# A change to a kernel

A Trainium2 kernel in raw Bass. Each change is traced through the code before it is run; then its result is given, and at the end why.

## The kernel

This version passes the check below. Parts that the changes do not touch are left out, as marked.

~~~python
from contextlib import ExitStack
import concourse.bass as bass
from concourse import mybir
F32 = mybir.dt.float32
F16 = mybir.dt.float16
BF16 = mybir.dt.bfloat16
ACT = mybir.ActivationFunctionType
ALU = mybir.AluOpType
AX = mybir.AxisListType
B, HW, C = 16, 16, 128
NPOS = HW * HW
TOK = B * NPOS
TILE = 512
IPT = TILE // NPOS
NT = TOK // TILE
PAIRS = NT // 2
QT = TILE // 128
DIM = 64
NE, HID = 8, 512
MC = HID // 128
TAPS = 9
PAD = HW + 2
STEPS = NPOS - 1
DT = 1.0 / STEPS
WSCALE = 256.0
NB = 2 * MC + 1
LN_CONV, LN_TOK = 1e-6, 1e-5
def build(nc, x, wkq, wv, wr, bkq, bv, br, wg, w1, b1, w2, b2, ck, cb, r1, r2, r3, rb, ident, iota, sel_e, sel_r, out):
    ctx = ExitStack()
    with ctx:
        def sb(name, shape, dt=F32):
            return ctx.enter_context(nc.sbuf_tensor(name, shape, dt))
        def sem(name):
            return ctx.enter_context(nc.semaphore(name))
        X = sb("X", [128, TOK])
        N = sb("N", [128, TOK])
        XT = sb("XT", [128, 2, QT, 128])
        ONES = sb("ONES", [128, 128])
        ID = sb("ID", [128, 128])
        D = sb("D", [128, 2, TILE])
        SQ = sb("SQ", [128, 2, TILE])
        SD = sb("SD", [128, 2, TILE])
        WKQ = sb("WKQ", [128, 128])
        WV = sb("WV", [128, DIM])
        WR = sb("WR", [DIM, 128])
        BKQ = sb("BKQ", [128, 1])
        BV = sb("BV", [DIM, 1])
        BR = sb("BR", [128, 1])
        KQ = sb("KQ", [128, 2, TILE])
        V = sb("V", [DIM, 2, TILE])
        TK = sb("TK", [128, 2, QT, 128])
        NM = sb("NM", [DIM, 2, 2 * IPT])
        SE = sb("SE", [DIM, 2, 2 * IPT])
        RP = sb("RP", [DIM, 2, IPT])
        GD = sb("GD", [DIM, 2, IPT, 128])
        OT = sb("OT", [DIM, 2, TILE])
        WG = sb("WG", [128, 128])
        LG = sb("LG", [128, 2, TILE])
        GP = sb("GP", [128, NT * QT, NE])
        GA = sb("GA", [128, NT * QT, NE])
        GO = sb("GO", [128, NT * QT, NE])
        GQ = sb("GQ", [128, NT * QT, NE])
        GR = sb("GR", [128, 8, NT * QT])
        IOTA = sb("IOTA", [128, NE])
        SS = sb("SS", [128, 2, QT, NE])
        ST = sb("ST", [NE, TOK])
        EPS = sb("EPS", [128, 2])
        SELE = sb("SELE", [NE, NE, 128])
        W1 = sb("W1", [128, NE, HID])
        B1 = sb("B1", [128, NE, MC])
        W2 = sb("W2", [128, NE, MC, 128])
        B2 = sb("B2", [NE, 128])
        G = sb("G", [128, 2, MC, TILE])
        CK = sb("CK", [128, TAPS, 128])
        CB = sb("CB", [128, 1])
        NP = sb("NP", [128, B, PAD, PAD])
        RH1, RL1 = sb("RH1", [128, MC, 128], F16), sb("RL1", [128, MC, 128], F16)
        RH2, RL2 = sb("RH2", [128, MC, MC, 128], F16), sb("RL2", [128, MC, MC, 128], F16)
        RH3, RL3 = sb("RH3", [128, MC, 128], F16), sb("RL3", [128, MC, 128], F16)
        RB = sb("RB", [NB, 5, 128])
        RBP = sb("RBP", [NB, 2, 128], BF16)
        BI = sb("BI", [128, 128], BF16)
        SELR = sb("SELR", [128, 3 * MC * B + B])
        SR = sb("SR", [128, 3 * MC * B + B], BF16)
        Z = sb("Z", [128, 2, B], F16)
        ZF = sb("ZF", [128, B])
        Y = sb("Y", [128, B])
        YA = sb("YA", [128, B])
        HA, HB = sb("HA", [128, MC, 2, B], F16), sb("HB", [128, MC, 2, B], F16)
        HAF, HBF = sb("HAF", [128, MC, B]), sb("HBF", [128, MC, B])
        HR = sb("HR", [128, MC, B])
        RW = G[:, :, :, :].rearrange("p a m n -> p (a m n)")
        R1F, R2F, R3F = RW[:, 0:512], RW[:, 512:2560], RW[:, 2560:3072]
        YS = N[:, :].rearrange("p (b s) -> p b s", b=B)
        PS = [ctx.enter_context(nc.psum_tensor(f"PS{i}", [128, 512], F32)) for i in range(8)]
        PA, PB = PS[0:2], PS[2:4]
# ... lines 97 to 103 left out
        ln_sd, ln_rec, ln_out = sem("ln_sd"), sem("ln_rec"), sem("ln_out")
# ... lines 105 to 110 left out
        np_zero, cv_y, cv_x = sem("np_zero"), sem("cv_y"), sem("cv_x")
        rk_split = sem("rk_split")
        rk_w, rk_z1, rk_zf, rk_z2, rk_y, rk_ya, rk_ys = (sem("rk_" + k) for k in ("w", "z1", "zf", "z2", "y", "ya", "ys"))
        rk_u, rk_a1, rk_af, rk_a2 = (sem("rk_" + k) for k in ("u", "a1", "af", "a2"))
        rk_v, rk_r, rk_b1, rk_bf, rk_b2, rk_k = (sem("rk_" + k) for k in ("v", "r", "b1", "bf", "b2", "k"))
        o_s, o_tr, o_c = sem("o_s"), sem("o_tr"), sem("o_c")
        o_out = [sem("o_out0"), sem("o_out1")]
        block = ctx.enter_context(nc.Block())
        def tile(i, par):
            return bass.ts(2 * i + par, TILE)
        def xblocks(dram, i, par):
            return dram[bass.ts(2 * i + par, TILE), :].rearrange("(q p) c -> p q c", p=128)
        WEIGHTS = [(ID[:, :], ident), (WKQ[:, :], wkq), (WV[:, :], wv), (WR[:, :], wr), (BKQ[:, :], bkq),
                   (BV[:, :], bv), (BR[:, :], br), (WG[:, 0:NE], wg), (B1[:, :, :], b1), (B2[:, :], b2),
                   (CB[:, :], cb), (IOTA[:, :], iota), (SELE[:, :, :], sel_e), (SELR[:, :], sel_r),
                   (RB[:, 0, :], rb), (W1[:, :, :], w1), (W2[:, :, :, :], w2), (R1F, r1), (R2F, r2), (R3F, r3)]
# ... lines 127 to 147 left out
        def _(gp):
            nc.gpsimd.memset(WG[:, :], 0.0).then_inc(ck_zero, 1)
            nc.gpsimd.memset(CK[:, :, :], 0.0).then_inc(ck_zero, 1)
            nc.gpsimd.memset(NP[:, :, :, :], 0.0).then_inc(np_zero, 1)
            gp.wait_ge(rk_y, 1)
            nc.gpsimd.tensor_copy(YS[:, :, 0], Y[:, :]).then_inc(rk_ys, 1)
            with gp.Fori(0, STEPS) as s:
                gp.wait_ge(rk_y, s + 2)
                nc.gpsimd.tensor_copy(YS[:, :, bass.ds(s + 1, 1)], Y[:, :].unsqueeze(2)).then_inc(rk_ys, 1)
        @block.tensor
        def _(pe):
            mm = nc.tensor.matmul
            def layer_norm(p):
                with pe.Fori(0, PAIRS) as i:
                    for par in range(2):
                        if p == 0:
                            pe.wait_ge(x_c, 2 * i + par + 1)
                        mm(PA[par][:, :], ONES[:, :], X[:, tile(i, par)], start=True, stop=True).then_inc(ln_mean, 1)
                    for par in range(2):
                        pe.wait_ge(ln_sq, NT * p + 2 * i + par + 1)
                        mm(PB[par][:, :], ONES[:, :], SQ[:, par], start=True, stop=True).then_inc(ln_var, 1)
# ... lines 169 to 176 left out
            pe.wait_ge(x_c, NT)
            layer_norm(0)
            with pe.Fori(0, PAIRS) as i:
                for par in range(2):
                    pe.wait_ge(ln_out, 2 * i + par + 1)
                    if par == 0:
                        pe.wait_ge(ln_sd, NT)
# ... lines 184 to 208 left out
            with pe.Fori(0, PAIRS) as i:
                for par in range(2):
                    pe.wait_ge(ln_out, NT + 2 * i + par + 1)
                    if par == 0:
                        pe.wait_ge(ln_sd, 2 * NT)
                    mm(PA[par][:, :], WG[:, :], N[:, tile(i, par)], start=True, stop=True).then_inc(g_l, 1)
                for par in range(2):
                    pe.wait_ge(g_lc, 2 * i + par + 1)
# ... lines 217 to 227 left out
            PH, PSC, PACC = PS[0:4], PS[4:6], PS[6]
# ... lines 229 to 231 left out
                def down(e):
                    for m in range(MC):
                        pe.wait_ge(mo_d, t * (NE * MC) + e * MC + m + 1)
                        mm(PACC[:, :], W2[:, e, m], G[:, e % 2, m], start=False,
                           stop=(e == NE - 1 and m == MC - 1)).then_inc(mo_w, 1)
# ... lines 237 to 259 left out
            FIRST = X[:, :].rearrange("p (b s) -> p b s", b=B)[:, :, 0]
# ... lines 261 to 263 left out
            PU, PV, PK = PS[4:6], PS[6:8], PS[0]
            S1, S2, S3 = SR[:, 0:64], SR[:, 64:192], SR[:, 192:208]
            def bias_u():
                for h in range(2):
                    mm(PU[h][:, 0:2 * B], BI[:, :], S1[:, bass.ts(h, 2 * B)], start=True, stop=False)
            pe.wait_ge(rk_w, 1)
            pe.wait_ge(cv_x, NT)
            bias_u()
            with pe.Fori(0, STEPS) as s:
                for j in range(4):
                    def half(h):
                        return 8 * s + 2 * j + h + 1
                    pe.wait_ge(rk_z1, 4 * s + j + 1)
                    for m in range(MC):
                        o = PU[m // 2][:, bass.ts(m % 2, B)]
                        mm(o, RH1[:, m], Z[:, 0], start=False, stop=False)
                        mm(o, RL1[:, m], Z[:, 0], start=False, stop=False)
                    pe.wait_ge(rk_z2, 4 * s + j + 1)
                    for m in range(MC):
                        t = mm(PU[m // 2][:, bass.ts(m % 2, B)], RH1[:, m], Z[:, 1], start=False, stop=(m % 2 == 1))
                        if m % 2:
                            t.then_inc(rk_u, 1)
                    for h in range(2):
                        mm(PV[h][:, 0:4 * B], BI[:, :], S2[:, bass.ts(h, 4 * B)], start=True, stop=False)
                    for kh in range(2):
                        pe.wait_ge(rk_a1, half(kh))
                        for m in range(MC):
                            for k in (2 * kh, 2 * kh + 1):
                                mm(PV[m // 2][:, 2 * B * (m % 2):2 * B * (m % 2) + B], RL2[:, k, m], HA[:, k, 0],
                                   start=False, stop=False)
                    pe.wait_ge(rk_a2, half(1))
                    for k in range(2):
                        for m in range(MC):
                            mm(PV[m // 2][:, bass.ts(m % 2, 2 * B)], RH2[:, k, m], HA[:, k], start=False, stop=False)
                    for m in range(MC):
                        for k in (2, 3):
                            t = mm(PV[m // 2][:, bass.ts(m % 2, 2 * B)], RH2[:, k, m], HA[:, k], start=False,
                                   stop=(m % 2 == 1 and k == 3))
                        if m % 2:
                            t.then_inc(rk_v, 1)
                    mm(PK[:, 0:B], BI[:, :], S3, start=True, stop=False)
                    bias_u()
                    for kh in range(2):
                        pe.wait_ge(rk_b1, half(kh))
                        for k in (2 * kh, 2 * kh + 1):
                            mm(PK[:, 0:B], RH3[:, k], HB[:, k, 0], start=False, stop=False)
                            mm(PK[:, 0:B], RL3[:, k], HB[:, k, 0], start=False, stop=False)
                    pe.wait_ge(rk_b2, half(1))
                    for k in range(MC):
                        t = mm(PK[:, 0:B], RH3[:, k], HB[:, k, 1], start=False, stop=(k == MC - 1))
                    t.then_inc(rk_k, 1)
            for h in range(2):
                mm(PU[h][:, 0:2 * B], BI[:, :], S1[:, bass.ts(h, 2 * B)], start=False, stop=True)
            with pe.Fori(0, PAIRS) as i:
                for par in range(2):
                    pe.wait_ge(o_s, 2 * i + par + 1)
                    for q in range(QT):
                        t = nc.tensor.transpose(PS[2 + par][:, bass.ts(q, 128)], SQ[:, par, bass.ts(q, 128)], ID[:, :])
# ... lines 322 to 324 left out
        def _(act):
            A = nc.scalar.activation
            def layer_norm(p, eps):
                with act.Fori(0, PAIRS) as i:
                    for par in range(2):
                        act.wait_ge(ln_dev, NT * p + 2 * i + par + 1)
                        A(SQ[:, par], D[:, par], ACT.Square).then_inc(ln_sq, 1)
                    for par in range(2):
                        act.wait_ge(ln_var, NT * p + 2 * i + par + 1)
                        A(SD[:, par], PB[par][:, :], ACT.Sqrt, bias=EPS[:, eps:eps + 1]).then_inc(ln_sd, 1)
# ... lines 335 to 340 left out
            with act.Fori(0, PAIRS) as i:
# ... lines 342 to 371 left out
            act.wait_ge(rk_w, 1)
# ... lines 373 to 385 left out
            PU = PS[4:6]
            with act.Fori(0, STEPS) as s:
                for j in range(4):
                    for h in range(2):
                        act.wait_ge(rk_u, 8 * s + 2 * j + h + 1)
                        src = PU[h][:, 0:2 * B].rearrange("p (m b) -> p m b", m=2)
                        A(HA[:, 2 * h:2 * h + 2, 0], src, ACT.Tanh, scale=1.0 / WSCALE).then_inc(rk_a1, 1)
                        A(HAF[:, 2 * h:2 * h + 2], src, ACT.Tanh, scale=1.0 / WSCALE).then_inc(rk_af, 1)
                    for h in range(2):
                        act.wait_ge(rk_r, 8 * s + 2 * j + h + 1)
                        src = HR[:, 2 * h:2 * h + 2]
                        A(HB[:, 2 * h:2 * h + 2, 0], src, ACT.Tanh, scale=1.0 / WSCALE).then_inc(rk_b1, 1)
                        A(HBF[:, 2 * h:2 * h + 2], src, ACT.Tanh, scale=1.0 / WSCALE).then_inc(rk_bf, 1)
            with act.Fori(0, PAIRS) as i:
                for par in range(2):
                    act.wait_ge(o_tr, 2 * i + par + 1)
                    if par == 0:
                        act.wait_ge(o_out[0], 16 * i)
                        act.wait_ge(o_out[1], 16 * i)
                    nc.scalar.copy(XT[:, par].rearrange("p q c -> p (q c)"), PS[2 + par][:, :]).then_inc(o_c, 1)
        @block.vector
        def _(dve):
            v = nc.vector
            TT, TS, STT = v.tensor_tensor, v.tensor_scalar, v.scalar_tensor_tensor
            def layer_norm(p):
                with dve.Fori(0, PAIRS) as i:
                    for par in range(2):
                        dve.wait_ge(ln_mean, NT * p + 2 * i + par + 1)
                        TT(D[:, par], X[:, tile(i, par)], PA[par][:, :], ALU.subtract).then_inc(ln_dev, 1)
                    for par in range(2):
                        dve.wait_ge(ln_sd, NT * p + 2 * i + par + 1)
                        v.reciprocal(SD[:, par], SD[:, par]).then_inc(ln_rec, 1)
                    for par in range(2):
                        dve.wait_ge(ln_rec, NT * p + 2 * i + par + 1)
                        if p == 2:
                            dst = NP[:, bass.ts(2 * i + par, IPT), 1:HW + 1, 1:HW + 1]
                            TT(dst, D[:, par].rearrange("p (b y x) -> p b y x", b=IPT, y=HW),
                               SD[:, par].rearrange("p (b y x) -> p b y x", b=IPT, y=HW), ALU.mult).then_inc(ln_out, 1)
                        else:
                            TT(N[:, tile(i, par)], D[:, par], SD[:, par], ALU.mult).then_inc(ln_out, 1)
                    dve.wait_ge(ln_out, NT * p + 2 * i + 2)
            v.memset(EPS[:, 0:1], LN_CONV)
            v.memset(EPS[:, 1:2], LN_TOK)
            v.memset(BI[:, :], 0.0)
# ... lines 430 to 433 left out
            PARTS = [(RH1, RL1, R1F, "p m n -> p (m n)"), (RH2, RL2, R2F, "p k m n -> p (k m n)"),
                     (RH3, RL3, R3F, "p m n -> p (m n)")]
            for hi, _lo, src, flat in PARTS:
                TS(hi[:].rearrange(flat), src, WSCALE, None, ALU.mult).then_inc(rk_split, 1)
            dve.wait_ge(rk_split, 3)
            for hi, lo, src, flat in PARTS:
                STT(lo[:].rearrange(flat), src, WSCALE, hi[:].rearrange(flat), ALU.mult, ALU.subtract).then_inc(rk_split, 1)
            v.tensor_copy(SR[:, :], SELR[:, :]).then_inc(rk_split, 1)
            TS(RB[:, 1], RB[:, 0], WSCALE, None, ALU.mult).then_inc(rk_split, 1)
            dve.wait_ge(rk_split, 8)
            v.tensor_copy(BI[0:NB, :], RB[:, 1]).then_inc(rk_split, 1)
            dve.wait_ge(rk_split, 9)
            TT(RB[:, 2], RB[:, 1], BI[0:NB, :], ALU.subtract).then_inc(rk_split, 1)
            dve.wait_ge(rk_split, 10)
            v.tensor_copy(RBP[:, 0], RB[:, 2]).then_inc(rk_split, 1)
            dve.wait_ge(rk_split, 11)
            v.tensor_copy(BI[32:32 + NB, :], RBP[:, 0])
            TT(RB[:, 3], RB[:, 2], RBP[:, 0], ALU.subtract).then_inc(rk_split, 1)
            dve.wait_ge(rk_split, 12)
            v.tensor_copy(BI[64:64 + NB, :], RB[:, 3]).then_inc(rk_w, 1)
# ... lines 454 to 484 left out
            def link(ins):
                links[0] += 1
                ins.then_inc(g_v, 1)
                dve.wait_ge(g_v, links[0])
            ALL = [128, NT * QT, NE]
            def wide(k):
                return GR[:, k].unsqueeze(2).to_broadcast(ALL)
            IO = IOTA[:, :].unsqueeze(1).to_broadcast(ALL)
# ... lines 493 to 535 left out
            FIRST = X[:, :].rearrange("p (b s) -> p b s", b=B)[:, :, 0]
# ... lines 537 to 541 left out
            TT(Z[:, 0], D[:, 0, 0:B], SD[:, 0, 0:B], ALU.mult).then_inc(rk_z1, 1)
            TT(Y[:, :], D[:, 0, 0:B], SD[:, 0, 0:B], ALU.mult).then_inc(rk_y, 1)
            dve.wait_ge(rk_y, 1)
            dve.wait_ge(rk_z1, 1)
            TT(Z[:, 1], Y[:, :], Z[:, 0], ALU.subtract).then_inc(rk_z2, 1)
            STAGE = [DT / 2, DT / 2, DT]
            WEIGHT = [DT / 6, DT / 3, DT / 3, DT / 6]
            PV, PK = PS[6:8], PS[0][:, 0:B]
            with dve.Fori(0, STEPS) as s:
                for j in range(4):
                    for h in range(2):
                        dve.wait_ge(rk_af, 8 * s + 2 * j + h + 1)
                        sl = slice(2 * h, 2 * h + 2)
                        TT(HA[:, sl, 1], HAF[:, sl], HA[:, sl, 0], ALU.subtract).then_inc(rk_a2, 1)
                    for h in range(2):
                        dve.wait_ge(rk_v, 8 * s + 2 * j + h + 1)
                        v.tensor_reduce(HR[:, 2 * h:2 * h + 2], PV[h][:, 0:4 * B].rearrange("p (m c b) -> p m b c", m=2, c=2),
                                        AX.X, ALU.add).then_inc(rk_r, 1)
                    for h in range(2):
                        dve.wait_ge(rk_bf, 8 * s + 2 * j + h + 1)
                        sl = slice(2 * h, 2 * h + 2)
                        TT(HB[:, sl, 1], HBF[:, sl], HB[:, sl, 0], ALU.subtract).then_inc(rk_b2, 1)
                    dve.wait_ge(rk_k, 4 * s + j + 1)
                    if j < 3:
                        STT(Z[:, 0], PK, STAGE[j] / WSCALE, Y[:, :], ALU.mult, ALU.add).then_inc(rk_z1, 1)
                        STT(ZF[:, :], PK, STAGE[j] / WSCALE, Y[:, :], ALU.mult, ALU.add).then_inc(rk_zf, 1)
                        dve.wait_ge(rk_zf, 3 * s + j + 1)
                        TT(Z[:, 1], ZF[:, :], Z[:, 0], ALU.subtract).then_inc(rk_z2, 1)
                        if j:
                            dve.wait_ge(rk_ya, 3 * s + j)
                        STT(YA[:, :], PK, WEIGHT[j] / WSCALE, (YA if j else Y)[:, :], ALU.mult, ALU.add).then_inc(rk_ya, 1)
                    else:
                        dve.wait_ge(rk_ya, 3 * s + 3)
                        STT(Z[:, 0], PK, WEIGHT[3] / WSCALE, YA[:, :], ALU.mult, ALU.add).then_inc(rk_z1, 1)
                        dve.wait_ge(rk_ys, s + 1)
                        STT(Y[:, :], PK, WEIGHT[3] / WSCALE, YA[:, :], ALU.mult, ALU.add).then_inc(rk_y, 1)
                        dve.wait_ge(rk_y, s + 2)
                        TT(Z[:, 1], Y[:, :], Z[:, 0], ALU.subtract).then_inc(rk_z2, 1)
# ... lines 580 to 584 left out
def kernel(**inputs):
# ... lines 586 to 590 left out
    sel_r = np.zeros((128, 3 * MC * B + B), np.float32)
    for part in range(3):
        for m in range(MC):
            sel_r[32 * part + m, m * B:(m + 1) * B] = 1
            sel_r[32 * part + MC + m, MC * B + 2 * m * B:MC * B + (2 * m + 1) * B] = 1
        sel_r[32 * part + 2 * MC, 3 * MC * B:] = 1
    sel_e = np.zeros((NE, NE, 128), np.float32)
    for e in range(NE):
        sel_e[e, e] = 1
    arrays = {
# ... lines 601 to 614 left out
        "rb": np.concatenate([f["L1_ffn_b1"].reshape(MC, 128), f["L1_ffn_b2"].reshape(MC, 128), f["L1_ffn_b3"][None]]),
        "ident": np.eye(128, dtype=np.float32),
        "iota": np.tile(np.arange(NE, dtype=np.float32), (128, 1)),
        "sel_e": sel_e, "sel_r": sel_r,
# ... lines 619 to 621 left out
    for name, a in arrays.items():
        feed[f"in_{name}"] = t(a)
        args.append(nc.dram_tensor(f"in_{name}", a.shape, mybir.dt.from_np(a.dtype), kind="ExternalInput").ap())
    args.append(nc.dram_tensor("out", (TOK, C), F32, kind="ExternalOutput").ap())
# ... lines 626 to 629 left out
~~~

## The check

Each version is built for the chip and then run in the instruction-level simulator with its race detector on. The run must end, and the outputs must be finite and agree with the reference within bounds. A version can fail by a data race, a semaphore race, a deadlock, NaN or inf, wrong values, a read of memory that it has not written, or a refusal by the build. The simulator fills memory that was never written with NaN and refuses most reads of bytes that still belong to an earlier tile. The race detector takes semaphore waits and drains, with what follows from them, as order. Queue order serves between TensorE's matmuls and transposes, except in the row-tile case below; on another engine it does not order a compute instruction's write after an earlier compute instruction's read, whatever the distance. It also counts as data races, when nothing orders them, two engines on one PSUM bank and 32-partition quadrant, reads included; two matmuls from different row tiles of one tiling mode into one bank and quadrant; and two Pool instructions in which different Q7 cores both read or both write the same 16 partitions, the cores being counted from each operand's start partition. A wait on an engine's compute instruction covers its earlier compute instructions. Most reads of SBUF or PSUM bytes last written under another tensor's name are refused, padding included.

## Change 1, to the kernel above

~~~diff
--- before.py
+++ after.py
@@ -22,10 +22,12 @@
 PAD = HW + 2
 STEPS = NPOS - 1
 DT = 1.0 / STEPS
-WSCALE = 256.0
-NB = 2 * MC + 1
+SCALE_V = 2.0 ** 8
+SCALE_U = 2.0 ** 16
+COEF = (DT / 2, DT, DT / 6)
+COEF_OF = (0, 0, 1, 2)
 LN_CONV, LN_TOK = 1e-6, 1e-5
-def build(nc, x, wkq, wv, wr, bkq, bv, br, wg, w1, b1, w2, b2, ck, cb, r1, r2, r3, rb, ident, iota, sel_e, sel_r, out):
+def build(nc, x, wkq, wv, wr, bkq, bv, br, wg, w1, b1, w2, b2, ck, cb, r1, r2, r3, r3n, rb1, rb2, rb3, ident, iota, sel_e, out):
     ctx = ExitStack()
     with ctx:
         def sb(name, shape, dt=F32):
@@ -46,16 +48,16 @@
         BKQ = sb("BKQ", [128, 1])
         BV = sb("BV", [DIM, 1])
         BR = sb("BR", [128, 1])
-        KQ = sb("KQ", [128, 2, TILE])
+        KQ = D
         V = sb("V", [DIM, 2, TILE])
-        TK = sb("TK", [128, 2, QT, 128])
+        TK = SQ[:, :, :].rearrange("p a (q c) -> p a q c", q=QT)
         NM = sb("NM", [DIM, 2, 2 * IPT])
         SE = sb("SE", [DIM, 2, 2 * IPT])
         RP = sb("RP", [DIM, 2, IPT])
         GD = sb("GD", [DIM, 2, IPT, 128])
-        OT = sb("OT", [DIM, 2, TILE])
+        OT = SD[0:DIM, :, :]
         WG = sb("WG", [128, 128])
-        LG = sb("LG", [128, 2, TILE])
+        LG = SQ
         GP = sb("GP", [128, NT * QT, NE])
         GA = sb("GA", [128, NT * QT, NE])
         GO = sb("GO", [128, NT * QT, NE])
@@ -74,25 +76,34 @@
         CK = sb("CK", [128, TAPS, 128])
         CB = sb("CB", [128, 1])
         NP = sb("NP", [128, B, PAD, PAD])
-        RH1, RL1 = sb("RH1", [128, MC, 128], F16), sb("RL1", [128, MC, 128], F16)
         RH2, RL2 = sb("RH2", [128, MC, MC, 128], F16), sb("RL2", [128, MC, MC, 128], F16)
         RH3, RL3 = sb("RH3", [128, MC, 128], F16), sb("RL3", [128, MC, 128], F16)
-        RB = sb("RB", [NB, 5, 128])
-        RBP = sb("RBP", [NB, 2, 128], BF16)
-        BI = sb("BI", [128, 128], BF16)
-        SELR = sb("SELR", [128, 3 * MC * B + B])
-        SR = sb("SR", [128, 3 * MC * B + B], BF16)
-        Z = sb("Z", [128, 2, B], F16)
-        ZF = sb("ZF", [128, B])
+        RHU = sb("RHU", [128, 3, MC, MC, 128], F16)
+        RLU = sb("RLU", [128, 3, MC, MC, 128], F16)
+        IDU, IDV = sb("IDU", [128, 128], BF16), sb("IDV", [128, 128], BF16)
+        RB1, RB2 = sb("RB1", [128, MC]), sb("RB2", [128, MC])
+        RB3, RB3D = sb("RB3", [128, 1]), sb("RB3D", [128, 1])
+        G0 = sb("G0", [128, MC])
+        CW = sb("CW", [128, MC, B])
+        CI = sb("CI", [128, 4, MC, 2, B], F16)
+        R1K = sb("R1K", [128, HID])
+        UI = sb("UI", [128, MC, 2, B], F16)
+        AI = sb("AI", [128, MC, 2, B], F16)
+        US = sb("US", [128, MC * B])
+        DA = sb("DA", [128, MC * B])
+        AS = sb("AS", [128, MC * B])
         Y = sb("Y", [128, B])
-        YA = sb("YA", [128, B])
+        YD = sb("YD", [128, B])
         HA, HB = sb("HA", [128, MC, 2, B], F16), sb("HB", [128, MC, 2, B], F16)
-        HAF, HBF = sb("HAF", [128, MC, B]), sb("HBF", [128, MC, B])
-        HR = sb("HR", [128, MC, B])
+        FA = sb("FA", [128, MC, B])
+        FB = sb("FB", [128, 4, MC, B])
+        HS, HT, HQ = (sb(n, [128, MC, B]) for n in ("HS", "HT", "HQ"))
+        HSS = sb("HSS", [128, MC, 2, B], F16)
         RW = G[:, :, :, :].rearrange("p a m n -> p (a m n)")
-        R1F, R2F, R3F = RW[:, 0:512], RW[:, 512:2560], RW[:, 2560:3072]
+        R1F, R2F, R3F, R3N = RW[:, 0:512], RW[:, 512:2560], RW[:, 2560:3072], RW[:, 3072:3584]
         YS = N[:, :].rearrange("p (b s) -> p b s", b=B)
-        PS = [ctx.enter_context(nc.psum_tensor(f"PS{i}", [128, 512], F32)) for i in range(8)]
+        PSUM = ctx.enter_context(nc.psum_tensor("PSUM", [128, 8, 512], F32))
+        PS = [PSUM[:, i] for i in range(8)]
         PA, PB = PS[0:2], PS[2:4]
         w_in = sem("w_in")
         x_in = [sem("x_in0"), sem("x_in1")]
@@ -109,10 +120,10 @@
         g_ss, g_st, g_sc = sem("g_ss"), sem("g_st"), sem("g_sc")
         mo_h, mo_g, mo_s, mo_d, mo_w, mo_acc, mo_x = (sem("mo_" + k) for k in ("h", "g", "s", "d", "w", "acc", "x"))
         np_zero, cv_y, cv_x = sem("np_zero"), sem("cv_y"), sem("cv_x")
-        rk_split = sem("rk_split")
-        rk_w, rk_z1, rk_zf, rk_z2, rk_y, rk_ya, rk_ys = (sem("rk_" + k) for k in ("w", "z1", "zf", "z2", "y", "ya", "ys"))
-        rk_u, rk_a1, rk_af, rk_a2 = (sem("rk_" + k) for k in ("u", "a1", "af", "a2"))
-        rk_v, rk_r, rk_b1, rk_bf, rk_b2, rk_k = (sem("rk_" + k) for k in ("v", "r", "b1", "bf", "b2", "k"))
+        rk_split, rk_13, rk_w = sem("rk_split"), sem("rk_13"), sem("rk_w")
+        rk_p, rk_r, rk_hi, rk_f, rk_lo = (sem("rk_" + k) for k in ("p", "r", "hi", "f", "lo"))
+        rk_ui, rk_ai, rk_us, rk_da, rk_as, rk_u0 = (sem("rk_" + k) for k in ("ui", "ai", "us", "da", "as", "u0"))
+        rk_hr, rk_hs, rk_hq, rk_k, rk_yd, rk_y, rk_ys = (sem("rk_" + k) for k in ("hr", "hs", "hq", "k", "yd", "y", "ys"))
         o_s, o_tr, o_c = sem("o_s"), sem("o_tr"), sem("o_c")
         o_out = [sem("o_out0"), sem("o_out1")]
         block = ctx.enter_context(nc.Block())
@@ -122,8 +133,10 @@
             return dram[bass.ts(2 * i + par, TILE), :].rearrange("(q p) c -> p q c", p=128)
         WEIGHTS = [(ID[:, :], ident), (WKQ[:, :], wkq), (WV[:, :], wv), (WR[:, :], wr), (BKQ[:, :], bkq),
                    (BV[:, :], bv), (BR[:, :], br), (WG[:, 0:NE], wg), (B1[:, :, :], b1), (B2[:, :], b2),
-                   (CB[:, :], cb), (IOTA[:, :], iota), (SELE[:, :, :], sel_e), (SELR[:, :], sel_r),
-                   (RB[:, 0, :], rb), (W1[:, :, :], w1), (W2[:, :, :, :], w2), (R1F, r1), (R2F, r2), (R3F, r3)]
+                   (CB[:, :], cb), (IOTA[:, :], iota), (SELE[:, :, :], sel_e), (RB1[:, :], rb1), (RB2[:, :], rb2),
+                   (RB3[:, :], rb3), (W1[:, :, :], w1), (W2[:, :, :, :], w2), (R1F, r1), (R2F, r2), (R3F, r3), (R3N, r3n)]
+        def count(s, j, layer, h):
+            return 16 * s + 4 * j + 2 * layer + h + 1
         @block.sync
         def _(sp):
             for par in range(2):
@@ -151,9 +164,25 @@
             nc.gpsimd.memset(NP[:, :, :, :], 0.0).then_inc(np_zero, 1)
             gp.wait_ge(rk_y, 1)
             nc.gpsimd.tensor_copy(YS[:, :, 0], Y[:, :]).then_inc(rk_ys, 1)
-            with gp.Fori(0, STEPS) as s:
-                gp.wait_ge(rk_y, s + 2)
-                nc.gpsimd.tensor_copy(YS[:, :, bass.ds(s + 1, 1)], Y[:, :].unsqueeze(2)).then_inc(rk_ys, 1)
+            g = nc.gpsimd
+            def stage_sum(s):
+                gp.wait_ge(rk_f, count(s, 3, 1, 1))
+                g.tensor_tensor(HS[:, :, :], FB[:, 0], FB[:, 3], ALU.add).then_inc(rk_hr, 1)
+                g.tensor_tensor(HT[:, :, :], FB[:, 1], FB[:, 2], ALU.add).then_inc(rk_hr, 1)
+                gp.wait_ge(rk_hr, 2 * s + 2)
+                g.tensor_tensor(HS[:, :, :], HS[:, :, :], HT[:, :, :], ALU.add).then_inc(rk_hq, 1)
+                gp.wait_ge(rk_hq, 3 * s + 1)
+                g.tensor_tensor(HQ[:, :, :], HS[:, :, :], HT[:, :, :], ALU.add).then_inc(rk_hq, 1)
+                g.tensor_tensor(HSS[:, :, 0], HS[:, :, :], HT[:, :, :], ALU.add).then_inc(rk_hq, 1)
+                gp.wait_ge(rk_hq, 3 * s + 3)
+                g.tensor_tensor(HSS[:, :, 1], HQ[:, :, :], HSS[:, :, 0], ALU.subtract).then_inc(rk_hs, 1)
+            stage_sum(0)
+            with gp.Fori(1, STEPS) as s:
+                gp.wait_ge(rk_y, s + 1)
+                g.tensor_copy(YS[:, :, bass.ds(s, 1)], Y[:, :].unsqueeze(2)).then_inc(rk_ys, 1)
+                stage_sum(s)
+            gp.wait_ge(rk_y, STEPS + 1)
+            g.tensor_copy(YS[:, :, STEPS], Y[:, :]).then_inc(rk_ys, 1)
         @block.tensor
         def _(pe):
             mm = nc.tensor.matmul
@@ -174,13 +203,19 @@
                     for q in range(QT):
                         t = nc.tensor.transpose(PA[par][:, bass.ts(q, 128)], XT[:, par, q], ID[:, :])
                     t.then_inc(x_tr, 1)
+            for k in range(MC):
+                mm(PS[4 + k], R3N[:, bass.ts(k, 128)], R1F, start=True, stop=True)
             pe.wait_ge(x_c, NT)
+            for m in range(MC):
+                t = mm(PA[0][:, m:m + 1], R1F[:, bass.ts(m, 128)], RB3[:, :], start=(m == 0), stop=(m == MC - 1))
+            t.then_inc(rk_13, 1)
+            pe.wait_ge(rk_w, 1)
             layer_norm(0)
             with pe.Fori(0, PAIRS) as i:
                 for par in range(2):
                     pe.wait_ge(ln_out, 2 * i + par + 1)
                     if par == 0:
-                        pe.wait_ge(ln_sd, NT)
+                        pe.wait_ge(ln_out, NT)
                     mm(PA[par][:, :], WKQ[:, :], N[:, tile(i, par)], start=True, stop=True)
                     mm(PB[par][0:DIM, :], WV[:, :], N[:, tile(i, par)], start=True, stop=True).then_inc(at_p, 1)
                 for par in range(2):
@@ -210,7 +245,7 @@
                 for par in range(2):
                     pe.wait_ge(ln_out, NT + 2 * i + par + 1)
                     if par == 0:
-                        pe.wait_ge(ln_sd, 2 * NT)
+                        pe.wait_ge(ln_out, 2 * NT)
                     mm(PA[par][:, :], WG[:, :], N[:, tile(i, par)], start=True, stop=True).then_inc(g_l, 1)
                 for par in range(2):
                     pe.wait_ge(g_lc, 2 * i + par + 1)
@@ -261,70 +296,81 @@
             mm(PA[0][:, 0:B], ONES[:, :], FIRST, start=True, stop=True).then_inc(ln_mean, 1)
             pe.wait_ge(ln_sq, 3 * NT + 1)
             mm(PB[0][:, 0:B], ONES[:, :], SQ[:, 0, 0:B], start=True, stop=True).then_inc(ln_var, 1)
-            PU, PV, PK = PS[4:6], PS[6:8], PS[0]
-            S1, S2, S3 = SR[:, 0:64], SR[:, 64:192], SR[:, 192:208]
-            def bias_u():
+            pe.wait_ge(rk_y, 1)
+            for m in range(MC):
+                t = mm(PS[6][:, bass.ts(m, B)], R1K[:, bass.ts(m, 128)], Y[:, :], start=(m == 0), stop=(m == MC - 1))
+            t.then_inc(rk_u0, 1)
+            PP, PK = PS[0:2], PS[4]
+            W = 2 * 2 * B
+            def inject(ident, what, start):
                 for h in range(2):
-                    mm(PU[h][:, 0:2 * B], BI[:, :], S1[:, bass.ts(h, 2 * B)], start=True, stop=False)
-            pe.wait_ge(rk_w, 1)
-            pe.wait_ge(cv_x, NT)
-            bias_u()
-            with pe.Fori(0, STEPS) as s:
+                    mm(PP[h][:, 0:W], ident[:, :], what[:, 2 * h:2 * h + 2], start=start, stop=False)
+            def layer(s, j, lay, hi, lo, src, late):
+                for kh in range(2):
+                    pe.wait_ge(rk_hi, count(s, j, lay, kh))
+                    for m in range(MC):
+                        for k in (2 * kh, 2 * kh + 1):
+                            mm(PP[m // 2][:, 2 * B * (m % 2):2 * B * (m % 2) + B], lo[:, k, m], src[:, k, 0],
+                               start=False, stop=False)
+                late()
+                pe.wait_ge(rk_lo, count(s, j, lay, 0))
+                for k in (0, 1):
+                    for m in range(MC):
+                        mm(PP[m // 2][:, bass.ts(m % 2, 2 * B)], hi[:, k, m], src[:, k], start=False, stop=False)
+                pe.wait_ge(rk_lo, count(s, j, lay, 1))
+                for m in range(MC):
+                    for k in (2, 3):
+                        t = mm(PP[m // 2][:, bass.ts(m % 2, 2 * B)], hi[:, k, m], src[:, k], start=False,
+                               stop=(m % 2 == 1 and k == 3))
+                    if m % 2:
+                        t.then_inc(rk_p, 1)
+            def state_product():
+                for k in range(MC):
+                    mm(PK[:, 0:B], RH3[:, k], HSS[:, k, 0], start=(k == 0), stop=False)
+                    mm(PK[:, 0:B], RL3[:, k], HSS[:, k, 0], start=False, stop=False)
+                for k in range(MC):
+                    t = mm(PK[:, 0:B], RH3[:, k], HSS[:, k, 1], start=False, stop=(k == MC - 1))
+                t.then_inc(rk_k, 1)
+            def step(s, first):
                 for j in range(4):
-                    def half(h):
-                        return 8 * s + 2 * j + h + 1
-                    pe.wait_ge(rk_z1, 4 * s + j + 1)
-                    for m in range(MC):
-                        o = PU[m // 2][:, bass.ts(m % 2, B)]
-                        mm(o, RH1[:, m], Z[:, 0], start=False, stop=False)
-                        mm(o, RL1[:, m], Z[:, 0], start=False, stop=False)
-                    pe.wait_ge(rk_z2, 4 * s + j + 1)
-                    for m in range(MC):
-                        t = mm(PU[m // 2][:, bass.ts(m % 2, B)], RH1[:, m], Z[:, 1], start=False, stop=(m % 2 == 1))
-                        if m % 2:
-                            t.then_inc(rk_u, 1)
-                    for h in range(2):
-                        mm(PV[h][:, 0:4 * B], BI[:, :], S2[:, bass.ts(h, 4 * B)], start=True, stop=False)
-                    for kh in range(2):
-                        pe.wait_ge(rk_a1, half(kh))
-                        for m in range(MC):
-                            for k in (2 * kh, 2 * kh + 1):
-                                mm(PV[m // 2][:, 2 * B * (m % 2):2 * B * (m % 2) + B], RL2[:, k, m], HA[:, k, 0],
-                                   start=False, stop=False)
-                    pe.wait_ge(rk_a2, half(1))
-                    for k in range(2):
-                        for m in range(MC):
-                            mm(PV[m // 2][:, bass.ts(m % 2, 2 * B)], RH2[:, k, m], HA[:, k], start=False, stop=False)
-                    for m in range(MC):
-                        for k in (2, 3):
-                            t = mm(PV[m // 2][:, bass.ts(m % 2, 2 * B)], RH2[:, k, m], HA[:, k], start=False,
-                                   stop=(m % 2 == 1 and k == 3))
-                        if m % 2:
-                            t.then_inc(rk_v, 1)
-                    mm(PK[:, 0:B], BI[:, :], S3, start=True, stop=False)
-                    bias_u()
-                    for kh in range(2):
-                        pe.wait_ge(rk_b1, half(kh))
-                        for k in (2 * kh, 2 * kh + 1):
-                            mm(PK[:, 0:B], RH3[:, k], HB[:, k, 0], start=False, stop=False)
-                            mm(PK[:, 0:B], RL3[:, k], HB[:, k, 0], start=False, stop=False)
-                    pe.wait_ge(rk_b2, half(1))
-                    for k in range(MC):
-                        t = mm(PK[:, 0:B], RH3[:, k], HB[:, k, 1], start=False, stop=(k == MC - 1))
-                    t.then_inc(rk_k, 1)
+                    pe.wait_ge(rk_r, count(s, j, 0, 1))
+                    inject(IDV, CI[:, 3], True)
+                    layer(s, j, 0, RH2, RL2, HA, lambda: None)
+                    pe.wait_ge(rk_r, count(s, j, 1, 1))
+                    inject(IDU, CI[:, COEF_OF[j]], True)
+                    if j in (1, 2):
+                        inject(IDU, UI, False)
+                    if j == 1 and not first:
+                        pe.wait_ge(rk_hs, s)
+                        state_product()
+                    def late(j=j):
+                        if j == 0:
+                            pe.wait_ge(rk_ui, s + 1)
+                            inject(IDU, UI, False)
+                        if j == 3:
+                            pe.wait_ge(rk_ai, s + 2)
+                            inject(IDU, AI, False)
+                    layer(s, j, 1, RHU[:, COEF_OF[j]], RLU[:, COEF_OF[j]], HB, late)
+            pe.wait_ge(rk_ai, 1)
             for h in range(2):
-                mm(PU[h][:, 0:2 * B], BI[:, :], S1[:, bass.ts(h, 2 * B)], start=False, stop=True)
+                mm(PP[h][:, 0:W], IDU[:, :], AI[:, 2 * h:2 * h + 2], start=True, stop=True).then_inc(rk_p, 1)
+            step(0, True)
+            with pe.Fori(1, STEPS) as s:
+                step(s, False)
+            pe.wait_ge(rk_hs, STEPS)
+            state_product()
             with pe.Fori(0, PAIRS) as i:
                 for par in range(2):
                     pe.wait_ge(o_s, 2 * i + par + 1)
                     for q in range(QT):
-                        t = nc.tensor.transpose(PS[2 + par][:, bass.ts(q, 128)], SQ[:, par, bass.ts(q, 128)], ID[:, :])
+                        t = nc.tensor.transpose(PS[5 + par][:, bass.ts(q, 128)], SQ[:, par, bass.ts(q, 128)], ID[:, :])
                     t.then_inc(o_tr, 1)
                 pe.wait_ge(o_c, 2 * i + 2)
         @block.scalar
         def _(act):
             A = nc.scalar.activation
             def layer_norm(p, eps):
+                nc.scalar.preload_act_table_set("sqrt_and_others")
                 with act.Fori(0, PAIRS) as i:
                     for par in range(2):
                         act.wait_ge(ln_dev, NT * p + 2 * i + par + 1)
@@ -338,6 +384,7 @@
                     nc.scalar.copy(X[:, tile(i, par)], PA[par][:, :]).then_inc(x_c, 1)
             act.wait_ge(consts, 1)
             layer_norm(0, 0)
+            nc.scalar.preload_act_table_set("exp_and_others")
             with act.Fori(0, PAIRS) as i:
                 for par in range(2):
                     act.wait_ge(at_p, 2 * i + par + 1)
@@ -369,6 +416,7 @@
                 for par in range(2):
                     act.wait_ge(g_st, 2 * i + par + 1)
                     nc.scalar.copy(ST[:, tile(i, par)], PA[par][0:NE, :]).then_inc(g_sc, 1)
+            nc.scalar.preload_act_table_set("gelu_and_others")
             act.wait_ge(rk_w, 1)
             with act.Fori(0, NT) as t:
                 for e in range(NE):
@@ -383,26 +431,26 @@
             A(SQ[:, 0, 0:B], D[:, 0, 0:B], ACT.Square).then_inc(ln_sq, 1)
             act.wait_ge(ln_var, 3 * NT + 1)
             A(SD[:, 0, 0:B], PB[0][:, 0:B], ACT.Sqrt, bias=EPS[:, 1:2]).then_inc(ln_sd, 1)
-            PU = PS[4:6]
-            with act.Fori(0, STEPS) as s:
+            nc.scalar.preload_act_table_set("gelu_and_others")
+            def step(s, first):
                 for j in range(4):
-                    for h in range(2):
-                        act.wait_ge(rk_u, 8 * s + 2 * j + h + 1)
-                        src = PU[h][:, 0:2 * B].rearrange("p (m b) -> p m b", m=2)
-                        A(HA[:, 2 * h:2 * h + 2, 0], src, ACT.Tanh, scale=1.0 / WSCALE).then_inc(rk_a1, 1)
-                        A(HAF[:, 2 * h:2 * h + 2], src, ACT.Tanh, scale=1.0 / WSCALE).then_inc(rk_af, 1)
-                    for h in range(2):
-                        act.wait_ge(rk_r, 8 * s + 2 * j + h + 1)
-                        src = HR[:, 2 * h:2 * h + 2]
-                        A(HB[:, 2 * h:2 * h + 2, 0], src, ACT.Tanh, scale=1.0 / WSCALE).then_inc(rk_b1, 1)
-                        A(HBF[:, 2 * h:2 * h + 2], src, ACT.Tanh, scale=1.0 / WSCALE).then_inc(rk_bf, 1)
+                    for lay, hi, f, scale in ((0, HA, FA, SCALE_U), (1, HB, FB[:, j], SCALE_V)):
+                        if j == 0 and lay == 1 and not first:
+                            act.wait_ge(rk_hr, 2 * s)
+                        for h in range(2):
+                            act.wait_ge(rk_r, count(s, j, lay, h))
+                            src = PSUM[:, 2 + h, 0:2 * B].rearrange("p (m b) -> p m b", m=2)
+                            A(hi[:, 2 * h:2 * h + 2, 0], src, ACT.Tanh, scale=1.0 / scale).then_inc(rk_hi, 1)
+                            A(f[:, 2 * h:2 * h + 2], src, ACT.Tanh, scale=1.0 / scale).then_inc(rk_f, 1)
+            step(0, True)
+            with act.Fori(1, STEPS) as s:
+                step(s, False)
             with act.Fori(0, PAIRS) as i:
                 for par in range(2):
                     act.wait_ge(o_tr, 2 * i + par + 1)
-                    if par == 0:
-                        act.wait_ge(o_out[0], 16 * i)
-                        act.wait_ge(o_out[1], 16 * i)
-                    nc.scalar.copy(XT[:, par].rearrange("p q c -> p (q c)"), PS[2 + par][:, :]).then_inc(o_c, 1)
+                    nc.scalar.copy(XT[:, par].rearrange("p q c -> p (q c)"), PS[5 + par][:, :]).then_inc(o_c, 1)
+                act.wait_ge(o_out[0], 16 * i + 16)
+                act.wait_ge(o_out[1], 16 * i + 16)
         @block.vector
         def _(dve):
             v = nc.vector
@@ -426,31 +474,37 @@
                     dve.wait_ge(ln_out, NT * p + 2 * i + 2)
             v.memset(EPS[:, 0:1], LN_CONV)
             v.memset(EPS[:, 1:2], LN_TOK)
-            v.memset(BI[:, :], 0.0)
             v.memset(GD[:, :, :, :], 0.0)
             v.memset(ONES[:, :], 1.0 / C).then_inc(consts, 1)
             dve.wait_ge(w_in, 16 * len(WEIGHTS))
             dve.wait_ge(consts, 1)
-            PARTS = [(RH1, RL1, R1F, "p m n -> p (m n)"), (RH2, RL2, R2F, "p k m n -> p (k m n)"),
-                     (RH3, RL3, R3F, "p m n -> p (m n)")]
-            for hi, _lo, src, flat in PARTS:
-                TS(hi[:].rearrange(flat), src, WSCALE, None, ALU.mult).then_inc(rk_split, 1)
-            dve.wait_ge(rk_split, 3)
-            for hi, lo, src, flat in PARTS:
-                STT(lo[:].rearrange(flat), src, WSCALE, hi[:].rearrange(flat), ALU.mult, ALU.subtract).then_inc(rk_split, 1)
-            v.tensor_copy(SR[:, :], SELR[:, :]).then_inc(rk_split, 1)
-            TS(RB[:, 1], RB[:, 0], WSCALE, None, ALU.mult).then_inc(rk_split, 1)
-            dve.wait_ge(rk_split, 8)
-            v.tensor_copy(BI[0:NB, :], RB[:, 1]).then_inc(rk_split, 1)
-            dve.wait_ge(rk_split, 9)
-            TT(RB[:, 2], RB[:, 1], BI[0:NB, :], ALU.subtract).then_inc(rk_split, 1)
-            dve.wait_ge(rk_split, 10)
-            v.tensor_copy(RBP[:, 0], RB[:, 2]).then_inc(rk_split, 1)
-            dve.wait_ge(rk_split, 11)
-            v.tensor_copy(BI[32:32 + NB, :], RBP[:, 0])
-            TT(RB[:, 3], RB[:, 2], RBP[:, 0], ALU.subtract).then_inc(rk_split, 1)
-            dve.wait_ge(rk_split, 12)
-            v.tensor_copy(BI[64:64 + NB, :], RB[:, 3]).then_inc(rk_w, 1)
+            flat2, flat3 = "p k m n -> p (k m n)", "p m n -> p (m n)"
+            PARTS = [(RH2[:].rearrange(flat2), RL2[:].rearrange(flat2), R2F, SCALE_V),
+                     (RH3[:].rearrange(flat3), RL3[:].rearrange(flat3), R3F, SCALE_V)]
+            dve.wait_ge(rk_13, 1)
+            for c in range(3):
+                PARTS.append((RHU[:, c], RLU[:, c], PSUM[:, 4:8].rearrange("p k (m n) -> p k m n", m=MC), SCALE_U * COEF[c]))
+            for hi, _lo, src, scale in PARTS:
+                TS(hi, src, scale, None, ALU.mult).then_inc(rk_split, 1)
+            dve.wait_ge(rk_split, 5)
+            for hi, lo, src, scale in PARTS:
+                for k in range(MC) if len(lo.shape) == 4 else (slice(None),):
+                    STT(lo[:, k], src[:, k], scale, hi[:, k], ALU.mult, ALU.subtract)
+            v.tensor_copy(R1K[:, :], R1F)
+            TS(IDU[:, :], ID[:, :], SCALE_U, None, ALU.mult)
+            TS(IDV[:, :], ID[:, :], SCALE_V, None, ALU.mult)
+            TS(RB3D[:, :], RB3[:, :], DT, None, ALU.mult)
+            v.tensor_copy(G0[:, :], PA[0][:, 0:MC]).then_inc(rk_split, 1)
+            dve.wait_ge(rk_split, 6)
+            for n in range(4):
+                src = (G0 if n < 3 else RB2)[:, :].unsqueeze(2).to_broadcast([128, MC, B])
+                TS(CW[:, :, :], src, COEF[n] if n < 3 else 1.0, None, ALU.mult).then_inc(rk_split, 1)
+                dve.wait_ge(rk_split, 7 + 3 * n)
+                v.tensor_copy(CI[:, n, :, 0], CW[:, :, :]).then_inc(rk_split, 1)
+                dve.wait_ge(rk_split, 8 + 3 * n)
+                TT(CI[:, n, :, 1], CW[:, :, :], CI[:, n, :, 0], ALU.subtract).then_inc(rk_split, 1)
+                dve.wait_ge(rk_split, 9 + 3 * n)
+            v.memset(YD[:, :], 0.0).then_inc(rk_w, 1)
             layer_norm(0)
             with dve.Fori(0, PAIRS) as i:
                 for par in range(2):
@@ -539,44 +593,71 @@
             dve.wait_ge(ln_sd, 3 * NT + 1)
             v.reciprocal(SD[:, 0, 0:B], SD[:, 0, 0:B]).then_inc(ln_rec, 1)
             dve.wait_ge(ln_rec, 3 * NT + 1)
-            TT(Z[:, 0], D[:, 0, 0:B], SD[:, 0, 0:B], ALU.mult).then_inc(rk_z1, 1)
             TT(Y[:, :], D[:, 0, 0:B], SD[:, 0, 0:B], ALU.mult).then_inc(rk_y, 1)
-            dve.wait_ge(rk_y, 1)
-            dve.wait_ge(rk_z1, 1)
-            TT(Z[:, 1], Y[:, :], Z[:, 0], ALU.subtract).then_inc(rk_z2, 1)
-            STAGE = [DT / 2, DT / 2, DT]
-            WEIGHT = [DT / 6, DT / 3, DT / 3, DT / 6]
-            PV, PK = PS[6:8], PS[0][:, 0:B]
-            with dve.Fori(0, STEPS) as s:
+            dve.wait_ge(rk_u0, 1)
+            TT(US[:, :].rearrange("p (m b) -> p m b", m=MC), PS[6][:, 0:MC * B].rearrange("p (m b) -> p m b", m=MC),
+               RB1[:, :].unsqueeze(2).to_broadcast([128, MC, B]), ALU.add).then_inc(rk_us, 1)
+            dve.wait_ge(rk_us, 1)
+            US3 = US[:, :].rearrange("p (m b) -> p m b", m=MC)
+            AS3 = AS[:, :].rearrange("p (m b) -> p m b", m=MC)
+            v.tensor_copy(AI[:, :, 0], US3).then_inc(rk_us, 1)
+            dve.wait_ge(rk_us, 2)
+            TT(AI[:, :, 1], US3, AI[:, :, 0], ALU.subtract).then_inc(rk_ai, 1)
+            HALF = [PSUM[:, 2, 0:2 * B], PSUM[:, 3, 0:2 * B]]
+            BOTH = PSUM[:, 2:4, 0:2 * B]
+            def two(a):
+                return a[:, :].rearrange("p (h n) -> p h n", h=2)
+            def step(s, first):
                 for j in range(4):
-                    for h in range(2):
-                        dve.wait_ge(rk_af, 8 * s + 2 * j + h + 1)
-                        sl = slice(2 * h, 2 * h + 2)
-                        TT(HA[:, sl, 1], HAF[:, sl], HA[:, sl, 0], ALU.subtract).then_inc(rk_a2, 1)
-                    for h in range(2):
-                        dve.wait_ge(rk_v, 8 * s + 2 * j + h + 1)
-                        v.tensor_reduce(HR[:, 2 * h:2 * h + 2], PV[h][:, 0:4 * B].rearrange("p (m c b) -> p m b c", m=2, c=2),
-                                        AX.X, ALU.add).then_inc(rk_r, 1)
-                    for h in range(2):
-                        dve.wait_ge(rk_bf, 8 * s + 2 * j + h + 1)
-                        sl = slice(2 * h, 2 * h + 2)
-                        TT(HB[:, sl, 1], HBF[:, sl], HB[:, sl, 0], ALU.subtract).then_inc(rk_b2, 1)
-                    dve.wait_ge(rk_k, 4 * s + j + 1)
-                    if j < 3:
-                        STT(Z[:, 0], PK, STAGE[j] / WSCALE, Y[:, :], ALU.mult, ALU.add).then_inc(rk_z1, 1)
-                        STT(ZF[:, :], PK, STAGE[j] / WSCALE, Y[:, :], ALU.mult, ALU.add).then_inc(rk_zf, 1)
-                        dve.wait_ge(rk_zf, 3 * s + j + 1)
-                        TT(Z[:, 1], ZF[:, :], Z[:, 0], ALU.subtract).then_inc(rk_z2, 1)
-                        if j:
-                            dve.wait_ge(rk_ya, 3 * s + j)
-                        STT(YA[:, :], PK, WEIGHT[j] / WSCALE, (YA if j else Y)[:, :], ALU.mult, ALU.add).then_inc(rk_ya, 1)
-                    else:
-                        dve.wait_ge(rk_ya, 3 * s + 3)
-                        STT(Z[:, 0], PK, WEIGHT[3] / WSCALE, YA[:, :], ALU.mult, ALU.add).then_inc(rk_z1, 1)
-                        dve.wait_ge(rk_ys, s + 1)
-                        STT(Y[:, :], PK, WEIGHT[3] / WSCALE, YA[:, :], ALU.mult, ALU.add).then_inc(rk_y, 1)
-                        dve.wait_ge(rk_y, s + 2)
-                        TT(Z[:, 1], Y[:, :], Z[:, 0], ALU.subtract).then_inc(rk_z2, 1)
+                    for lay, hi, f in ((0, HA, FA), (1, HB, FB[:, j])):
+                        if lay == 1:
+                            if j:
+                                dve.wait_ge(rk_da, 3 * s + j)
+                            else:
+                                dve.wait_ge(rk_us, 2 * s + 3)
+                        for h in range(2):
+                            dve.wait_ge(rk_p, count(s, j, lay, h))
+                            v.tensor_reduce(HALF[h].rearrange("p (m b) -> p m b", m=2),
+                                            PS[h][:, 0:4 * B].rearrange("p (m c b) -> p m b c", m=2, c=2),
+                                            AX.X, ALU.add).then_inc(rk_r, 1)
+                        if lay == 1 and j == 0:
+                            TS(UI[:, :, 0], US3, 1.0 / SCALE_U, None, ALU.mult).then_inc(rk_us, 1)
+                            dve.wait_ge(rk_us, 2 * s + 4)
+                            STT(UI[:, :, 1], US3, 1.0 / SCALE_U, UI[:, :, 0], ALU.mult, ALU.subtract).then_inc(rk_ui, 1)
+                        if lay == 1 and j == 3:
+                            dve.wait_ge(rk_as, 2 * s + 1)
+                            TS(AI[:, :, 0], AS3, 1.0 / SCALE_U, None, ALU.mult).then_inc(rk_as, 1)
+                            dve.wait_ge(rk_as, 2 * s + 2)
+                            STT(AI[:, :, 1], AS3, 1.0 / SCALE_U, AI[:, :, 0], ALU.mult, ALU.subtract).then_inc(rk_ai, 1)
+                        for h in range(2):
+                            dve.wait_ge(rk_f, count(s, j, lay, h))
+                            sl = slice(2 * h, 2 * h + 2)
+                            TT(hi[:, sl, 1], f[:, sl], hi[:, sl, 0], ALU.subtract).then_inc(rk_lo, 1)
+                        if lay == 0:
+                            if j == 0:
+                                v.tensor_copy(two(US), BOTH).then_inc(rk_us, 1)
+                            elif j == 1:
+                                STT(two(DA), two(US), -4.0, BOTH, ALU.mult, ALU.add).then_inc(rk_da, 1)
+                            elif j == 2:
+                                dve.wait_ge(rk_da, 3 * s + 1)
+                                STT(two(DA), BOTH, 2.0, two(DA), ALU.mult, ALU.add).then_inc(rk_da, 1)
+                            else:
+                                dve.wait_ge(rk_da, 3 * s + 2)
+                                TT(two(DA), BOTH, two(DA), ALU.add).then_inc(rk_da, 1)
+                                dve.wait_ge(rk_da, 3 * s + 3)
+                                STT(AS[:, :], DA[:, :], 1.0 / 3.0, US[:, :], ALU.mult, ALU.add).then_inc(rk_as, 1)
+                        if lay == 0 and j == 2 and not first:
+                            state(s)
+            def state(s):
+                dve.wait_ge(rk_k, s)
+                TS(YD[:, :], PS[4][:, 0:B], DT / 6 / SCALE_V, RB3D[:, :], ALU.mult, ALU.add).then_inc(rk_yd, 1)
+                dve.wait_ge(rk_yd, s)
+                dve.wait_ge(rk_ys, s)
+                TT(Y[:, :], Y[:, :], YD[:, :], ALU.add).then_inc(rk_y, 1)
+            step(0, True)
+            with dve.Fori(1, STEPS) as s:
+                step(s, False)
+            state(STEPS)
             dve.wait_ge(rk_ys, STEPS + 1)
             with dve.Fori(0, PAIRS) as i:
                 for par in range(2):
@@ -588,12 +669,6 @@
     from concourse.bass_utils import run_bass_kernel_spmd
     f = {k: np.asarray(a) for k, a in inputs.items()}
     t = np.ascontiguousarray
-    sel_r = np.zeros((128, 3 * MC * B + B), np.float32)
-    for part in range(3):
-        for m in range(MC):
-            sel_r[32 * part + m, m * B:(m + 1) * B] = 1
-            sel_r[32 * part + MC + m, MC * B + 2 * m * B:MC * B + (2 * m + 1) * B] = 1
-        sel_r[32 * part + 2 * MC, 3 * MC * B:] = 1
     sel_e = np.zeros((NE, NE, 128), np.float32)
     for e in range(NE):
         sel_e[e, e] = 1
@@ -612,10 +687,11 @@
         "r1": f["L1_ffn_W1"].T,
         "r2": f["L1_ffn_W2"].T.reshape(MC, 128, HID).transpose(1, 0, 2).reshape(128, MC * HID),
         "r3": f["L1_ffn_W3"].T.reshape(MC, 128, C).transpose(1, 0, 2).reshape(128, MC * C),
-        "rb": np.concatenate([f["L1_ffn_b1"].reshape(MC, 128), f["L1_ffn_b2"].reshape(MC, 128), f["L1_ffn_b3"][None]]),
+        "r3n": f["L1_ffn_W3"],
+        "rb1": f["L1_ffn_b1"].reshape(MC, 128).T, "rb2": f["L1_ffn_b2"].reshape(MC, 128).T, "rb3": f["L1_ffn_b3"][:, None],
         "ident": np.eye(128, dtype=np.float32),
         "iota": np.tile(np.arange(NE, dtype=np.float32), (128, 1)),
-        "sel_e": sel_e, "sel_r": sel_r,
+        "sel_e": sel_e,
     }
     nc = bacc.Bacc("TRN2", target_bir_lowering=False, num_devices=1)
     feed, args = {}, []
~~~

### Trace

1. Diff, in order.
 - Constants: `SCALE_V`, `SCALE_U`, `COEF`, `COEF_OF` replace `WSCALE`, `NB`.
 - SBUF: `KQ = D`, `TK` and `LG` on `SQ`, `OT` on `SD[0:DIM]`. New `RHU/RLU`, `IDU/IDV`, `CI`, `UI`, `AI`, `US`, `DA`, `AS`, `FA`, `FB`, `HS/HT/HQ/HSS`, `YD`. PSUM becomes one tensor of 8 banks.
 - Semaphores `rk_*` are renamed and `count(s,j,layer,h)` added.
 - Weights: `r3n`, `rb1..3` replace `rb`, `sel_r`.
 - Pool: `stage_sum`. PE: setup products, `rk_w` wait moved forward, `ln_sd` waits become `ln_out`, new recurrence. ACT: table preloads, tanh from banks 2 and 3. DVE: new setup, reduces PSUM to PSUM, `state`. Output transposes use banks 5 and 6.

2. Space, bytes per partition. X, N, ST, W1, W2, G: 98304. NP 20736. D, SQ, SD 12288. XT and V 8192. RH2/RL2/RH3/RL3 10240. RHU/RLU 24576. CK, SELE 8704. GP, GA, GO, GQ, GR 5120. The rest is near 14000. The total is about 202000, against roughly 208 KiB (212992) in the Trainium skill on SBUF. It fits. Keeping the four aliased tensors separate would have added 16384 and overflowed.

3. Aliases: can ACT write `KQ` (D) while DVE still reads D? PE now waits `ln_out, NT` before the first `at_p`. All eight normalisations are complete then, and `ln_out` follows `ln_rec`, `ln_sd`, hence the ACT Square reads too. PE's own reads of SQ precede. `LG` has the same guard with `2 * NT`. In the other direction, LN 1 writes D after `ln_mean`, which PE issues after its attention products. SQ follows `ln_dev`, SD follows `ln_var`. The attention and gate bodies are partly left out; the printed guards close the phase edges.

4. Setup matmuls. `R3N[:, block k]` is [c, hid_k], `R1F` is [c, hid]. Bank 4+k becomes (W1·W3) transposed with rows hid_k, the layout `RHU[:, c, k, m]` needs. 512 fp32 is one bank. G0 is W1·b3: column m=0 starts and clears the bits, columns 1..3 overwrite. `x_c >= NT` precedes it, so ACT is done with bank 0. `rk_13` covers the bank 4..7 products. PE then waits `rk_w`, so no bank is touched while DVE reads it. ACT overwrites G (R1F..R3N, 3584 of 4096 columns) only after `rk_w`. The initial PE load wait is in left-out lines; the earlier transpose already needs ID.

5. `rk_split`: five TS give 5, the G0 copy gives 6, covering the uncounted STT results. For n=0 the counts are 7, 8, 9; for n=3 they are 16, 17, 18. The waits 7+3n, 8+3n, 9+3n match, so CW is not rewritten early. The `rk_w` memset follows. No cycle: `rk_13` needs the X copies, the weights and DVE's `consts` memset, which DVE issues before its wait on `rk_13`.

6. Legality. IDU is 65536, out of fp16 range but exact in bf16. Moving CI is fp16; both are two-byte floats, and the Trainium skill does not say such a pair is barred. Each DVE instruction has one PSUM tensor input (`BOTH` with `DA`; `PS[6]` with RB1). The PSUM writes of the reduce are fp32. Pool touches only SBUF. `preload_act_table_set` is a builder call whose body is unseen.

7. `rk_p`. The initial injects give 1 and 2 = count(0,0,0,·). Layer 0 gives 3, 4 = count(0,0,1,·). Layer 1 gives 5, 6 = count(0,1,0,·). At s=254, j=3, layer 1 the consumer waits 4079, 4080, and PE ends at 4082. `rk_r`, `rk_hi`, `rk_f`, `rk_lo` each advance 16 a step and match.

8. Banks 0/1. DVE reduces bank 0 after PE has finished m=0,1, while PE writes bank 1. The next start=True inject waits `rk_r, count(...,1)`, after both reduces. Inject columns 0:64 are [m, c, b], the same as the products. The only start is the inject, so no bits are lost midway.

9. Banks 2/3. ACT reads bank 2 after its `rk_r`, while DVE may write bank 3. Does the next reduce overtake? DVE has waited both `rk_f` for the lo subtractions. DVE's own read of `BOTH`, then its write of HALF, needs a wait. At j=0 it is `rk_us, 2s+3`: s=0 has 2 from setup plus the copy, 3; s=254 gives 511. For j=1,2,3 it is `rk_da` 3s+1, 3s+2, 3s+3. All are produced by exactly the last read of `BOTH`. This closes the same-engine write after read.

10. US, UI, AI, AS. `rk_us` 2s+4 is the UI hi write. `rk_ui` s+1 is waited late in j=0, and j=1,2 reuse it. `rk_as` runs 2s+1, 2s+2; `rk_ai` is 1 initially, then s+2. A rewrite of UI or AI follows `rk_p` values issued after PE's last read. DA at j=1 overwrites what the AS update read; `rk_as, 2s+1` was waited.

11. Arithmetic. u2, u3, u4 use DT/2, DT/2, DT. DA becomes u2 - 4u + 2u3 + u4, AS is u + DA/3, plus DT/6·k4: the RK4 update. The first US is unscaled and AI carries it through IDU; afterwards US is scaled by 65536 and UI/AI divide it. CI[0..2] carry coef·W1·b3, CI[3] carries b2 with IDV. `HQ` is F0+F3+2(F1+F2); YD is DT/6/256·PK + DT·b3. The fp16 hi/lo residue is near 1e-7, small over 255 steps.

12. Pool. `rk_hr` 2s+2, `rk_hq` 3s+1 and 3s+3 match three increments. HS and HT are rewritten after 3s+3. Is HQ rewritten after its last read, counted only by `rk_hs`? The next pass waits `rk_y, s+1`, which needs `rk_k s`, which needs `rk_hs s`. That chain also frees HSS from PE. All operands start at partition 0.

13. FB. ACT overwrites FB[:,0] at step s after `rk_hr, 2*s`, both Pool reads of step s-1. DVE's reads precede the `rk_r` ACT waits.

14. Y and bank 4. At s=1 PE waits `rk_hs 1`, produces `rk_k 1`; DVE at j=2 waits it, `rk_yd 1` and `rk_ys 1`, raising `rk_y` to 2. Pool copies column 1. At s=254 `rk_k` is 254; the last product and `state(255)` give `rk_y` 256, and Pool's last copy gives `rk_ys` 256 = STEPS+1. The next start on bank 4 follows `rk_r` of a later stage, covering the DVE read. YD's rewrite follows the same chain. No circular wait.

15. The dropped `cv_x` wait: PE now waits `rk_y, 1`, which depends on the LN of the finished X; nearby conv waits are left out. Bank 6 is read after `rk_u0`; the output transposes come later. ACT waits both `o_out` at each trip's end, so XT is free for the next.

16. Weighing: no fault was found. The riskiest new access is the reduce into banks 2/3 over DVE's own read of `BOTH`, closed by `rk_us, 2s+3` and `rk_da, 3s+j`. Residual risk lies in the left-out attention lines under the aliases, the preload call and the mixed bf16/fp16 matmul. The forecast is a pass.

Verdict before the run: it passes the check (chance of passing: 82 in 100).

### Result

The version passed the check.

## Why change 1 passed

A near version failed with a data race:

~~~text
PsumBankConflict: PSUM bank conflict (core 0): DVE READ(PSUM) and the earlier Activation READ(PSUM) both use PSUM bank 2, partitions 0-31, and nothing orders them: the earlier instruction is Activation instruction #397 and engine DVE is only synchronized with Activation instructions through #395.
Prior Instruction I-1943 : ACT Activation out=[dt.float32@FA_set:[[64, 128], [1, 32]]] in=[dt.float32@PSUM_set+1024:[[4096, 128], [1, 32]], 0, 0.0000152587890625, 0] func=ActivationFunctionType.Tanh  update:S[rk_f]++1
[cut]
~~~

From that version to this one (the hunks that bear on the fault; 3 others are left out):

~~~diff
--- before.py
+++ after.py
@@ -615,6 +621,18 @@
                                             PS[h][:, 0:4 * B].rearrange("p (m c b) -> p m b c", m=2, c=2),
                                             AX.X, ALU.add).then_inc(rk_r, 1)
+                        if lay == 1 and j == 0:
+                            TS(UI[:, :, 0], US3, 1.0 / SCALE_U, None, ALU.mult).then_inc(rk_us, 1)
+                            dve.wait_ge(rk_us, 2 * s + 4)
+                            STT(UI[:, :, 1], US3, 1.0 / SCALE_U, UI[:, :, 0], ALU.mult, ALU.subtract).then_inc(rk_ui, 1)
+                        if lay == 1 and j == 3:
+                            dve.wait_ge(rk_as, 2 * s + 1)
+                            TS(AI[:, :, 0], AS3, 1.0 / SCALE_U, None, ALU.mult).then_inc(rk_as, 1)
+                            dve.wait_ge(rk_as, 2 * s + 2)
+                            STT(AI[:, :, 1], AS3, 1.0 / SCALE_U, AI[:, :, 0], ALU.mult, ALU.subtract).then_inc(rk_ai, 1)
+                        for h in range(2):
+                            dve.wait_ge(rk_f, count(s, j, lay, h))
+                            sl = slice(2 * h, 2 * h + 2)
+                            TT(hi[:, sl, 1], f[:, sl], hi[:, sl, 0], ALU.subtract).then_inc(rk_lo, 1)
                         if lay == 0:
-                            dve.wait_ge(rk_r, count(s, j, 0, 1))
                             if j == 0:
                                 v.tensor_copy(two(US), BOTH).then_inc(rk_us, 1)
@@ -629,18 +647,4 @@
                                 dve.wait_ge(rk_da, 3 * s + 3)
                                 STT(AS[:, :], DA[:, :], 1.0 / 3.0, US[:, :], ALU.mult, ALU.add).then_inc(rk_as, 1)
-                        for h in range(2):
-                            dve.wait_ge(rk_f, count(s, j, lay, h))
-                            sl = slice(2 * h, 2 * h + 2)
-                            TT(hi[:, sl, 1], f[:, sl], hi[:, sl, 0], ALU.subtract).then_inc(rk_lo, 1)
-                        if lay == 0 and j == 0:
-                            dve.wait_ge(rk_us, 2 * s + 3)
-                            TS(UI[:, :, 0], US3, 1.0 / SCALE_U, None, ALU.mult).then_inc(rk_us, 1)
-                            dve.wait_ge(rk_us, 2 * s + 4)
-                            STT(UI[:, :, 1], US3, 1.0 / SCALE_U, UI[:, :, 0], ALU.mult, ALU.subtract).then_inc(rk_ui, 1)
-                        if lay == 0 and j == 3:
-                            dve.wait_ge(rk_as, 2 * s + 1)
-                            TS(AI[:, :, 0], AS3, 1.0 / SCALE_U, None, ALU.mult).then_inc(rk_as, 1)
-                            dve.wait_ge(rk_as, 2 * s + 2)
-                            STT(AI[:, :, 1], AS3, 1.0 / SCALE_U, AI[:, :, 0], ALU.mult, ALU.subtract).then_inc(rk_ai, 1)
                         if lay == 0 and j == 2 and not first:
                             state(s)
~~~

In layer 0, ACT reads bank 2 + h twice for each half h, for `HA` and `FA`, while DVE must read both banks through `BOTH` for `US` or `DA`. The check counts two engines on one PSUM bank and quadrant as a race, reads included. The PSUM page states the same for the chip.

Here DVE runs `dve.wait_ge(rk_f, count(s, j, lay, h))` for both halves before `if lay == 0`. `rk_f` is raised by the second tanh of a half, and a wait on it covers the `HA` tanh before it. So ACT has left both banks when DVE reads `BOTH`.

The near version placed those waits after the `BOTH` reads and put only `dve.wait_ge(rk_r, count(s, j, 0, 1))` before them. `rk_r` is DVE's own reduce count and says nothing of ACT. Its message fits: the earlier access is the `FA` tanh on `PSUM_set+1024`, scale 1/65536, incrementing `rk_f`, and DVE was synchronized two ACT instructions short. The message as cut does not name the DVE instruction, but in the printed recurrence DVE only writes banks 2 and 3 through its reduces and reads them only through `BOTH`.

In the other direction, the next reduces wait `rk_us, 2 * s + 3` or `rk_da, 3 * s + j`. Layer-1 tanhs wait on those reduces' `rk_r`, so they cannot meet the `BOTH` read.

The trace in hindsight. The forecast was right. Step 9 came nearest: it noted "DVE has waited both `rk_f` for the lo subtractions", which is the protecting wait, but used it only for the next reduce. It never asked about an ACT read beside DVE's read of `BOTH`, and step 16 ranked DVE's own write after read as riskiest. Recounted: 202176 bytes of printed tensors, the wait `rk_us, 2 * s + 3` reaches 511 at s=254 (`rk_us` itself ends at 512), `rk_p` ends at 4082 and `rk_y` at 256. The pass settles, for build and simulator, step 6's doubts on bf16 `IDU` with fp16 `CI` and on the preload call. Steps 3, 4 and 15 rest partly on left-out lines.

To carry over. When two engines read the same PSUM bank and 32-partition quadrant after one producer, check that a wait on the other reader's completion count, or other waits or drains with what follows from them, orders one read after the other; a wait on the producer's semaphore alone does not separate the two reads.
